# Graph-network kernel: four-step loop body, reordered ScalarE and VectorE step schedules, and the last pair's tail shared between two engines

A Trainium2 kernel in raw Bass, reviewed for correctness before it was run.

## The reference

~~~python
import numpy as np
import jax
import jax.numpy as jnp
def _softmax(x, axis=-1):
    return jax.nn.softmax(x, axis=axis)
def _gelu(x):
    return jax.nn.gelu(x, approximate=True)
def _silu(x):
    return jax.nn.silu(x)
def _sigmoid(x):
    return jax.nn.sigmoid(x)
def _layernorm(x, axis=-1, eps=1e-05):
    m = jnp.mean(x, axis=axis, keepdims=True)
    v = jnp.var(x, axis=axis, keepdims=True)
    return (x - m) / jnp.sqrt(v + eps)
def _scatter_add(tgt, idx, src, axis=0):
    return tgt.at[idx].add(src)
def _segment_sum(src, seg, n):
    return jax.ops.segment_sum(src, seg, n)
kernel_name = 'mk_adj_resnorm_d2_adj_r2_251bb5'
def setup_inputs(seed: int=0):
    np.random.seed(seed)
    _w = jnp.asarray
    def _rec_inputs():
        import jax
        import jax.numpy as jnp
        _gk = jax.random.key(seed)
        x = -0.0003929 + 0.9999 * jax.random.normal(jax.random.fold_in(_gk, 1), (64, 128, 256), jnp.float32)
        _a = jax.random.bernoulli(jax.random.fold_in(_gk, 2), 0.03125, (64, 128, 128))
        _a = jnp.logical_or(_a, jnp.eye(128, dtype=bool))
        _af = _a.astype(jnp.float32)
        _af = _af * jax.random.uniform(jax.random.fold_in(_gk, 3), (64, 128, 128), jnp.float32, 0.05, 1)
        adj = _af
        return (x, adj)
    x, adj = _rec_inputs()
    def _L0_gnn_setup():
        import jax, jax.numpy as jnp
        import numpy as np
        EPS = 1e-06
        key = jax.random.key(seed)
        k1, k2, k3 = jax.random.split(key, 3)
        B, N, F, O = (8, 2048, 256, 256)
        x = jax.random.normal(k1, (B, N, F), dtype=jnp.float32)
        adj = jax.random.uniform(k2, (B, N, N), dtype=jnp.float32)
        W = jax.random.normal(k3, (O, 2 * F), dtype=jnp.float32) * (1.0 / np.sqrt(2 * F))
        return {'x': x, 'adj': adj, 'W': W}
    _L0_gnn_all = _L0_gnn_setup()
    _L0_gnn_in = {k: v for k, v in _L0_gnn_all.items() if k in ('W',)}
    del _L0_gnn_all
    def _L1_gnn_setup():
        import jax, jax.numpy as jnp
        import numpy as np
        EPS_LN = 1e-05
        def hypergraph_conv(x, adj, W, b):
            N, C, _ = adj.shape
            H = (adj != 0).astype(x.dtype)
            w = adj.reshape(N, -1)[:, :C]
            xw = jnp.einsum('ncd,hd->nch', x, W)
            Dn = jnp.einsum('nce,ne->nc', H, w)
            Dn = jnp.where(Dn > 0, 1.0 / Dn, 0.0)
            Be = H.sum(axis=1)
            Be = jnp.where(Be > 0, 1.0 / Be, 0.0)
            m = Be[:, :, None] * jnp.einsum('nce,nch->neh', H, xw)
            out = Dn[:, :, None] * jnp.einsum('nce,neh->nch', H, m)
            return out + b
        def layer_norm(x, g, b):
            mu = jnp.mean(x, axis=-1, keepdims=True)
            var = jnp.var(x, axis=-1, keepdims=True)
            return (x - mu) * jax.lax.rsqrt(var + EPS_LN) * g + b
        key = jax.random.key(seed)
        ks = jax.random.split(key, 4)
        N, C, Din, Dh, Dout = (16, 512, 256, 512, 256)
        x = jax.random.normal(ks[0], (N, C, Din), dtype=jnp.float32)
        adj = jax.random.uniform(ks[1], (N, C, C), dtype=jnp.float32, minval=0.1, maxval=1.0)
        W1 = jax.random.normal(ks[2], (Dh, Din), dtype=jnp.float32) * (1.0 / np.sqrt(Din))
        b1 = jnp.zeros((Dh,), dtype=jnp.float32)
        gamma = jnp.ones((Dh,), dtype=jnp.float32)
        beta = jnp.zeros((Dh,), dtype=jnp.float32)
        W2 = jax.random.normal(ks[3], (Dout, Dh), dtype=jnp.float32) * (1.0 / np.sqrt(Dh))
        b2 = jnp.zeros((Dout,), dtype=jnp.float32)
        return {'x': x, 'adj': adj, 'W1': W1, 'b1': b1, 'gamma': gamma, 'beta': beta, 'W2': W2, 'b2': b2}
    _L1_gnn_all = _L1_gnn_setup()
    _L1_gnn_in = {k: v for k, v in _L1_gnn_all.items() if k in ('W1', 'b1', 'gamma', 'beta', 'W2', 'b2')}
    del _L1_gnn_all
    return {'x': x, 'adj': adj, 'L0_gnn_W': _L0_gnn_in['W'], 'L1_gnn_W1': _L1_gnn_in['W1'], 'L1_gnn_b1': _L1_gnn_in['b1'], 'L1_gnn_gamma': _L1_gnn_in['gamma'], 'L1_gnn_beta': _L1_gnn_in['beta'], 'L1_gnn_W2': _L1_gnn_in['W2'], 'L1_gnn_b2': _L1_gnn_in['b2']}
def reference(x, adj, L0_gnn_W, L1_gnn_W1, L1_gnn_b1, L1_gnn_gamma, L1_gnn_beta, L1_gnn_W2, L1_gnn_b2):
    import jax
    import jax.numpy as jnp
    def _L0_gnn_ref(x, adj, W):
        import jax, jax.numpy as jnp
        import numpy as np
        EPS = 1e-06
        deg = jnp.sum(adj, axis=-1, keepdims=True)
        agg = jnp.einsum('bij,bjf->bif', adj, x) / jnp.maximum(deg, EPS)
        cat = jnp.concatenate([x, agg], axis=2)
        out = jnp.einsum('bnf,of->bno', cat, W)
        return jax.nn.relu(out)
    def _L1_gnn_ref(x, adj, W1, b1, gamma, beta, W2, b2):
        import jax, jax.numpy as jnp
        import numpy as np
        EPS_LN = 1e-05
        def hypergraph_conv(x, adj, W, b):
            N, C, _ = adj.shape
            H = (adj != 0).astype(x.dtype)
            w = adj.reshape(N, -1)[:, :C]
            xw = jnp.einsum('ncd,hd->nch', x, W)
            Dn = jnp.einsum('nce,ne->nc', H, w)
            Dn = jnp.where(Dn > 0, 1.0 / Dn, 0.0)
            Be = H.sum(axis=1)
            Be = jnp.where(Be > 0, 1.0 / Be, 0.0)
            m = Be[:, :, None] * jnp.einsum('nce,nch->neh', H, xw)
            out = Dn[:, :, None] * jnp.einsum('nce,neh->nch', H, m)
            return out + b
        def layer_norm(x, g, b):
            mu = jnp.mean(x, axis=-1, keepdims=True)
            var = jnp.var(x, axis=-1, keepdims=True)
            return (x - mu) * jax.lax.rsqrt(var + EPS_LN) * g + b
        h = jax.nn.relu(hypergraph_conv(x, adj, W1, b1))
        h = layer_norm(h, gamma, beta)
        y = hypergraph_conv(h, adj, W2, b2)
        return y + x
    x = _layernorm(x + _L0_gnn_ref(x, adj, L0_gnn_W), axis=-1)
    x = _layernorm(x + _L1_gnn_ref(x, adj, L1_gnn_W1, L1_gnn_b1, L1_gnn_gamma, L1_gnn_beta, L1_gnn_W2, L1_gnn_b2), axis=-1)
    return x
_drawn_inputs = setup_inputs
def setup_inputs(seed=0):
    import zlib
    import numpy as np
    out = dict(_drawn_inputs(seed))
    spreads = {'L1_gnn_b1': (0.0, 0.1),
     'L1_gnn_gamma': (1.0, 0.2),
     'L1_gnn_beta': (0.0, 0.1),
     'L1_gnn_b2': (0.0, 0.1)}
    factors = {}
    for name, (base, spread) in spreads.items():
        noise = np.random.default_rng([zlib.crc32(name.encode()), seed]).standard_normal(out[name].shape)
        drawn = base * np.exp(spread * noise) if base else spread * noise
        out[name] = jnp.asarray(drawn.astype(out[name].dtype))
    for name, factor in factors.items():
        out[name] = (out[name] * factor).astype(out[name].dtype)
    return out
~~~

## The kernel before

This version passed the check below.

Parts that the change does not touch are left out, as marked.

~~~python
import concourse.bass as bass
from concourse import mybir
from contextlib import ExitStack
def gnn_hypergraph_kernel(nc: bass.Bass, x: bass.AP, adj: bass.AP, gnn_w: bass.AP, w1: bass.AP,
                          b1: bass.AP, gamma: bass.AP, beta: bass.AP, w2: bass.AP, b2: bass.AP,
                          out: bass.AP):
    fp32 = mybir.dt.float32
    fp32r = mybir.dt.float32r
    bf16 = mybir.dt.bfloat16
    ALU = mybir.AluOpType
    ACT = mybir.ActivationFunctionType
    AX = mybir.AxisListType
    GRAPHS, P, D = x.shape
    HID = w1.shape[0]
    KD = D // P
    KH = HID // P
    PAIRS = GRAPHS // 2
    EPS_DEG = 1e-6
    EPS_LN = 1e-5
    TINY = 1.17549435e-38
    STAT = D + 2
    x_d = x.rearrange("(n g) p d -> n p g d", g=2)
# ... lines 23 to 25 left out
    with ctx:
        def sb(name, shape, dt=fp32):
            return ctx.enter_context(nc.sbuf_tensor(name, shape, dt))
        def sem(name):
            return ctx.enter_context(nc.semaphore(name))
# ... lines 31 to 78 left out
        x1_b2 = sb("x1_b2", [P, 2, 2, D])
        u_t = [sb(f"u_t_{part}", [P, KD, 2, P], fp32r) for part in ("high", "low")]
        h = sb("h", [P, KH, 2, P])
        h_split = [sb(f"h_{part}", [P, KH, 2, P], fp32r) for part in ("high", "low")]
# ... lines 83 to 88 left out
        veps_h = sb("veps_h", [P, 2])
        rstd_h = sb("rstd_h", [P, 2])
        q_sb = sb("q_sb", [P, 2, D])
        q_split = [sb(f"q_{part}", [P, 2, D], fp32r) for part in ("high", "low")]
        pre2 = sb("pre2", [P, 2, 2, D])
        stats2 = sb("stats2", [P, 2, 6])
        mv2 = sb("mv2", [P, 2, 2])
        veps2 = sb("veps2", [P, 2])
        rstd2 = sb("rstd2", [P, 2, 2])
        shift2 = sb("shift2", [P, 2, 2])
        out_sb = sb("out_sb", [P, 2, 2, D])
        bank = [ctx.enter_context(nc.psum_tensor(f"bank{i}", [P, 512], fp32)) for i in range(8)]
        ps_adj_t = bank[0][:, 0:2 * P]
# ... lines 102 to 105 left out
        ps_y = [bank[3], bank[4]]
        ps_u_t = bank[5]
        ps_f = [bank[3][:, D:2 * D], bank[4][:, D:2 * D]]
        ps_z = [bank[6], bank[7]]
        ps_z_last = [bank[0], bank[2]]
        ps_q = [bank[6], bank[7]]
        s_w_in = [sem(f"w{i}_in") for i in range(3)]
        s_vectors_in = sem("vectors_in")
# ... lines 114 to 124 left out
        s_centred = sem("w2_centred")
        s_x_in = [sem(f"x_in{i}") for i in range(2)]
        s_adj_in = [sem(f"adj_in{i}") for i in range(2)]
        s_stored = [sem(f"stored{i}") for i in range(2)]
        s_sums = sem("sums_ready")
        s_safe = sem("safe_ready")
# ... lines 131 to 159 left out
        s_x1_b2 = sem("x1_b2_ready")
        s_u_ps = sem("u_in_psum")
        s_u_hi = sem("u_t_high_ready")
        s_u_t = sem("u_t_ready")
        s_z_ps = sem("z_in_psum")
# ... lines 165 to 173 left out
        s_var_h = sem("var_h_ready")
        s_veps_h = sem("veps_h_ready")
        s_rstd_h = sem("rstd_h_ready")
        s_q = sem("q_ready")
        s_q_hi = sem("q_high_ready")
        s_q_lo = sem("q_low_ready")
        s_f_ps = sem("f_in_psum")
        s_pre2 = sem("pre2_ready")
        s_stats2 = sem("stats2_ready")
        s_mv2 = sem("mv2_ready")
        s_veps2 = sem("veps2_ready")
        s_rstd2 = sem("rstd2_ready")
        s_shift2 = sem("shift2_ready")
        s_out = sem("out_ready")
        CONSTS = 10
        HIGH, LOW = 0, 1
        PASSES = ((HIGH, HIGH), (HIGH, LOW), (LOW, HIGH))
        H_ORDER = [[(HIGH, 0), (HIGH, 1), (LOW, 0), (LOW, 1)], [(HIGH, 2), (HIGH, 3)], [(LOW, 2), (LOW, 3)]]
        def nth(i, c, per=1, k=0):
            return 2 * per * i + (per * c + k + 1)
        def loads(i, c):
            return 16 * i + 16 * (c // 2 + 1)
        def run(eng, step):
            for t in range(4):
                step(0, t)
            with eng.Fori(2, PAIRS // 2 - 2) as i:
                step(i, 0)
                step(i, 1)
            for t in range(PAIRS - 4, PAIRS + 3):
                step(0, t)
        def is_step(i, c, t):
            return isinstance(i, int) and c == t
        def live(i, c):
            return not isinstance(i, int) or 0 <= c < PAIRS
        def is_drain(i, c):
            return isinstance(i, int) and c >= PAIRS
        def splits_q(i, c):
            return live(i, c) and not is_drain(i, c + 2)
        def is_last(i, c):
            return is_step(i, c, PAIRS - 1)
        def z_banks(i, c):
            return ps_z_last if is_last(i, c) else ps_z
        def later(i, c, least):
            return not isinstance(i, int) or c >= least
        def sum_squares(ops, eng, i, c):
            for b in range(2):
                eng.wait_ge(s_h_sq, nth(i, c, 2, b))
                ops.tensor_tensor(h_sq2[:, b], h_sq[:, 2 * b], h_sq[:, 2 * b + 1], ALU.add).then_inc(s_h_sq2, 1)
            eng.wait_ge(s_h_sq2, nth(i, c, 2, 1))
            ops.tensor_tensor(h_sq1[:, :], h_sq2[:, 0], h_sq2[:, 1], ALU.add).then_inc(s_h_sq1, 1)
        block = ctx.enter_context(nc.Block())
        @block.sync
        def _(sp):
            def load_adj(i, c):
                slot = c % 2
                if later(i, c, 2):
                    sp.wait_ge(s_prep, nth(i, c - 2, 2, 1))
                    sp.wait_ge(s_adj_n, nth(i, c - 2, 2, 1))
                sp.dma_start(adj_sb[:, slot], adj_d[2 * i + c]).then_inc(s_adj_in[slot], 16)
                for g in range(2):
                    row = adj_d[2 * i + c, 0:1, g, :].to_broadcast([P, P])
                    sp.dma_start(hub_sb[:, slot, g], row).then_inc(s_adj_in[slot], 16)
            def load_x(i, c):
                slot = c % 2
                if later(i, c, 2):
                    sp.wait_ge(s_pre1, nth(i, c - 2, 2, 1))
                sp.dma_start(x_sb[:, slot], x_d[2 * i + c]).then_inc(s_x_in[slot], 16)
            load_x(0, 0)
            sp.dma_start(w0_raw[:, :, :], gnn_w.rearrange("(b p) f -> p b f", p=P)).then_inc(s_w_in[0], 16)
            load_adj(0, 0)
            sp.dma_start(w1_raw[:, :, :], w1.rearrange("(b p) f -> p b f", p=P)).then_inc(s_w_in[1], 16)
            load_x(0, 1)
            load_adj(0, 1)
            with nc.allow_non_contiguous_dma(reason="three vectors of 512, once"):
                for col, vec in ((b1_col, b1), (gamma_col, gamma), (beta_col, beta)):
                    sp.dma_start(col[:, :], vec.rearrange("(k p) -> p k", p=P)).then_inc(s_vectors_in, 16)
            sp.dma_start(b2_rows[:, :], b2.rearrange("(a d) -> a d", a=1).to_broadcast([P, D])).then_inc(s_vectors_in, 16)
            sp.dma_start(w2_raw[:, :, :], w2.rearrange("(b p) f -> p b f", p=P)).then_inc(s_w_in[2], 16)
            load_adj(0, 2)
            def step(i, c):
                if live(i, c + 3):
                    load_adj(i, c + 3)
                if live(i, c + 2):
                    load_x(i, c + 2)
                if live(i, c - 3):
                    sp.wait_ge(s_out, nth(i, c - 3, 2, 1))
                    sp.dma_start(out_d[2 * i + (c - 3)], out_sb[:, (c - 3) % 2]).then_inc(s_stored[(c - 3) % 2], 16)
            run(sp, step)
            for slot in range(2):
                sp.wait_ge(s_stored[slot], 16 * (PAIRS // 2))
        @block.gpsimd
        def _(pool):
            nc.gpsimd.memset(ident[:, :], 0.0).then_inc(s_consts, 1)
            nc.gpsimd.memset(ident_ones[:, 0:P], 0.0).then_inc(s_consts, 1)
            nc.gpsimd.memset(ones_col[:, :], 1.0).then_inc(s_consts, 1)
            nc.gpsimd.memset(ident_ones[:, P:P + 2], 1.0).then_inc(s_consts, 1)
            nc.gpsimd.memset(minus_half[:, :], -0.5).then_inc(s_consts, 1)
            nc.gpsimd.memset(floors[:, 0:2], EPS_DEG).then_inc(s_consts, 1)
            nc.gpsimd.memset(floors[:, 2:4], TINY).then_inc(s_consts, 1)
            nc.gpsimd.memset(w2g[:, :, D:D + 2], 1.0).then_inc(s_consts, 1)
            pool.wait_ge(s_consts, 8)
            for m in (ident, ident_ones):
                nc.gpsimd.affine_select(out=m[:, 0:P], in_=m[:, 0:P], compare_op=ALU.not_equal, fill=1.0,
                                        base=0, pattern=[[-1, P]], channel_multiplier=1).then_inc(s_consts, 1)
            pool.wait_ge(s_consts, CONSTS)
# ... lines 279 to 281 left out
            def low_part(low, full, high, s_low):
                nc.gpsimd.tensor_tensor(low, full, high.bitcast(fp32), ALU.subtract).then_inc(s_low, 1)
            def widen(wide, col):
                nc.gpsimd.tensor_copy(wide[:, :, :], col[:, :].unsqueeze(2).to_broadcast([P, KH, P])).then_inc(s_wide, 1)
            def step(i, c):
                if live(i, c):
                    pool.wait_ge(s_adj_hi, nth(i, c))
                    slot = c % 2
                    low_part(adj_t_split[LOW][:, slot], adj_t[:, :], adj_t_split[HIGH][:, slot], s_adj_lo)
                if is_step(i, c, 0):
                    widen(gamma_wide, gamma_col)
                if live(i, c - 2):
                    inverse_root(i, c - 2, rstd_h[:, :], veps_h, s_veps_h, s_rstd_h)
                if splits_q(i, c - 2):
                    if later(i, c - 2, 1):
                        pool.wait_ge(s_f_ps, nth(i, c - 3, 2, 1))
                    for g in range(2):
                        pool.wait_ge(s_q_hi, nth(i, c - 2, 2, g))
                        low_part(q_split[LOW][:, g], q_sb[:, g], q_split[HIGH][:, g], s_q_lo)
                if is_step(i, c, 1):
                    pool.wait_ge(s_w_hi[2], 1)
                    low_part(w2c[LOW][:, :], w2g[:, :], w2c[HIGH][:, :], s_w_lo[2])
                if live(i, c - 3):
                    inverse_root(i, c - 3, rstd2[:, (c - 3) % 2], veps2, s_veps2, s_rstd2)
                if splits_q(i, c - 1):
                    pool.wait_ge(s_g_hi, nth(i, c - 1))
                    slot = (c - 1) % 2
                    low_part(g_split[LOW][:, slot], g_sb[:, slot], g_split[HIGH][:, slot], s_g_lo)
                if live(i, c):
                    inverse_root(i, c, rstd1[:, :], veps1, s_veps1, s_rstd1)
                if live(i, c - 1) and not is_last(i, c - 1):
                    sum_squares(nc.gpsimd, pool, i, c - 1)
                if live(i, c):
# ... lines 315 to 317 left out
                    if later(i, c, 2):
                        pool.wait_ge(s_pre2, nth(i, c - 2, 2, 1))
                    for g in range(2):
                        nc.gpsimd.tensor_tensor(x1_b2[:, c % 2, g], x1[:, g], b2_half[:, :], ALU.add)\
                            .then_inc(s_x1_b2, 1)
            pool.wait_ge(s_vectors_in, 16 * 4)
            widen(beta_wide, beta_col)
            run(pool, step)
        @block.scalar
        def _(act):
            def copy_adj_t(i, c):
                act.wait_ge(s_adj_ps, nth(i, c))
                if later(i, c, 1):
                    act.wait_ge(s_adj_lo, nth(i, c - 1))
                nc.scalar.activation(adj_t[:, :], ps_adj_t, ACT.Copy).then_inc(s_adj_t, 1)
                nc.scalar.activation(adj_t_split[HIGH][:, c % 2], ps_adj_t, ACT.Copy).then_inc(s_adj_hi, 1)
                nc.scalar.activation(edges_dn_t[:, :], ps_edn_t, ACT.Copy).then_inc(s_edn_t, 1)
            def scale_adj(i, c):
                act.wait_ge(s_recips, nth(i, c))
                for g in range(2):
                    nc.scalar.activation(adj_n[:, g], adj_sb[:, c % 2, g], ACT.Copy, scale=recips[:, g:g + 1])\
                        .then_inc(s_adj_n, 1)
            def scale_edges(i, c):
                act.wait_ge(s_be, nth(i, c))
                for g in range(2):
                    nc.scalar.activation(edges_be_t[:, g], ps_edges_t[:, g, 0:P], ACT.Copy, scale=be[:, g:g + 1])\
                        .then_inc(s_ebe_t, 1)
            def relu_h(i, c, b):
                act.wait_ge(s_z_ps, nth(i, c, KH, 2 * b + 1))
                for m in (2 * b, 2 * b + 1):
                    nc.scalar.activation(h[:, m], z_banks(i, c)[b][:, (m % 2) * 2 * P:(m % 2 + 1) * 2 * P],
                                         ACT.Relu, bias=b1_col[:, m:m + 1]).then_inc(s_h, 1)
                act.wait_ge(s_h, nth(i, c, KH, 2 * b + 1))
                part = slice(2 * b, 2 * b + 2)
                nc.scalar.activation(h_split[HIGH][:, part], h[:, part], ACT.Copy).then_inc(s_h_hi, 1)
            def square_h(b):
                part = slice(2 * b, 2 * b + 2)
                nc.scalar.activation(h_sq[:, part], h[:, part], ACT.Square).then_inc(s_h_sq, 1)
            def copy_w2():
                for j in range(2):
                    act.wait_ge(s_w_ps[2], j + 1)
                    nc.scalar.activation(w2t[:, 2 * j:2 * j + 2], bank[6 + j][:, :], ACT.Copy).then_inc(s_w2t, 1)
            def scale_w2():
                act.wait_ge(s_w2t, 2)
                for k in range(KH):
                    nc.scalar.activation(w2g[:, k, 0:D], w2t[:, k, :], ACT.Copy, scale=gamma_col[:, k:k + 1])\
                        .then_inc(s_w2g, 1)
            def copy_x_t(i, c):
                act.wait_ge(s_x_ps, nth(i, c))
                nc.scalar.activation(x_t[HIGH][:, :], ps_x_t[:, :], ACT.Copy).then_inc(s_x_hi, 1)
            def high_parts(n, parts, banks):
                for k in range(KD):
                    act.wait_ge(s_w_ps[n], k + 1)
                    nc.scalar.activation(parts[HIGH][:, k], banks[k][:, :], ACT.Copy).then_inc(s_w_hi[n], 1)
            def step(i, c):
                if live(i, c - 1):
                    act.wait_ge(s_u_ps, nth(i, c - 1))
                    nc.scalar.activation(u_t[HIGH][:, :], ps_u_t[:, :], ACT.Copy).then_inc(s_u_hi, 1)
                if splits_q(i, c - 1):
                    if later(i, c - 1, 2):
                        act.wait_ge(s_f_ps, nth(i, c - 3, 2, 1))
                    slot = (c - 1) % 2
                    nc.scalar.activation(g_split[HIGH][:, slot], g_sb[:, slot], ACT.Copy).then_inc(s_g_hi, 1)
                if live(i, c):
                    for g in range(2):
                        act.wait_ge(s_y_ps, nth(i, c, 2, g))
                        nc.scalar.activation(yb[HIGH][:, g], ps_y[g][:, D:2 * D], ACT.Copy).then_inc(s_yb_hi, 1)
                if is_step(i, c, 0):
                    copy_adj_t(0, 0)
                    scale_edges(0, 0)
                    copy_w2()
                if is_step(i, c, 1):
                    act.wait_ge(s_centred, 1)
                    nc.scalar.activation(w2c[HIGH][:, :], w2g[:, :], ACT.Copy).then_inc(s_w_hi[2], 1)
                if splits_q(i, c - 2):
                    if later(i, c - 2, 1):
                        act.wait_ge(s_f_ps, nth(i, c - 3, 2, 1))
                    for g in range(2):
                        act.wait_ge(s_q, nth(i, c - 2, 2, g))
                        nc.scalar.activation(q_split[HIGH][:, g], q_sb[:, g], ACT.Copy).then_inc(s_q_hi, 1)
                if live(i, c):
                    act.wait_ge(s_g_ps, nth(i, c))
                    nc.scalar.activation(g_sb[:, c % 2], ps_g, ACT.Copy).then_inc(s_g, 1)
                if live(i, c + 1):
                    copy_x_t(i, c + 1)
                    scale_adj(i, c + 1)
                if is_step(i, c, 0):
                    scale_w2()
                if live(i, c - 1):
                    relu_h(i, c - 1, 0)
                    relu_h(i, c - 1, 1)
                    square_h(0)
                    square_h(1)
                if live(i, c + 1):
                    copy_adj_t(i, c + 1)
                    scale_edges(i, c + 1)
                if live(i, c - 3):
                    act.wait_ge(s_shift2, nth(i, c - 3))
                    if later(i, c - 3, 2):
                        act.wait_ge(s_stored[(c - 3) % 2], loads(i, c - 5))
                    for g in range(2):
                        nc.scalar.activation(out_sb[:, (c - 3) % 2, g], pre2[:, (c - 3) % 2, g], ACT.Identity,
                                             bias=shift2[:, (c - 3) % 2, g:g + 1],
                                             scale=rstd2[:, (c - 3) % 2, g:g + 1]).then_inc(s_out, 1)
            copy_x_t(0, 0)
            high_parts(0, wab, ps_y)
            scale_adj(0, 0)
            high_parts(1, w1t, ps_z)
            act.wait_ge(s_vectors_in, 16 * 4)
            run(act, step)
        @block.vector
        def _(dve):
            def low_part(parts, full, s_high, s_low, value):
                dve.wait_ge(s_high, value)
                nc.vector.tensor_tensor(parts[LOW][:, :], full, parts[HIGH][:, :].bitcast(fp32), ALU.subtract)\
                    .then_inc(s_low, 1)
            def low_parts(n, parts, banks):
                for k in range(KD):
                    dve.wait_ge(s_w_hi[n], k + 1)
                    nc.vector.tensor_tensor(parts[LOW][:, k], banks[k][:, :], parts[HIGH][:, k].bitcast(fp32),
                                            ALU.subtract).then_inc(s_w_lo[n], 1)
            def centre_w2():
                dve.wait_ge(s_beta_ps, 1)
                nc.vector.tensor_copy(beta_w2[:, :], bank[7][:, 0:D]).then_inc(s_beta_w2, 1)
                dve.wait_ge(s_sum_ps, 1)
                dve.wait_ge(s_w2g, KH)
                nc.vector.scalar_tensor_tensor(
                    out=w2g[:, :, 0:D], in0=bank[6][:, 0:D].unsqueeze(1).to_broadcast([P, KH, D]), scalar=-1.0 / HID,
                    in1=w2g[:, :, 0:D], op0=ALU.mult, op1=ALU.add).then_inc(s_centred, 1)
            def sum_adj(i, c):
                slot = c % 2
                a = adj_sb[:, slot]
                dve.wait_ge(s_adj_in[slot], 3 * loads(i, c))
                nc.vector.tensor_reduce(sums[:, 0:2], a, AX.X, ALU.add).then_inc(s_sums, 1)
                for g in range(2):
                    nc.vector.scalar_tensor_tensor(
                        out=picked[:, g], in0=adj_sb[:, slot, g], scalar=0.0, in1=hub_sb[:, slot, g],
                        op0=ALU.not_equal, op1=ALU.mult, accum_out=sums[:, 2 + g:3 + g]).then_inc(s_sums, 1)
                if later(i, c, 1):
                    dve.wait_ge(s_adj_ps, nth(i, c - 1))
                nc.vector.tensor_scalar(edges[:, :], a, 0.0, None, ALU.not_equal).then_inc(s_prep, 1)
            def invert_sums(i, c):
                dve.wait_ge(s_sums, nth(i, c, 3, 2))
                nc.vector.tensor_tensor(safe[:, :], sums[:, :], floors[:, :], ALU.max).then_inc(s_safe, 1)
                dve.wait_ge(s_safe, nth(i, c))
                if later(i, c, 1):
                    dve.wait_ge(s_adj_n, nth(i, c - 1, 2, 1))
                nc.vector.reciprocal(recips[:, :], safe[:, :]).then_inc(s_recips, 1)
            def scale_edges(i, c):
                dve.wait_ge(s_recips, nth(i, c))
                nc.vector.scalar_tensor_tensor(out=dn[:, :], in0=sums[:, 2:4], scalar=0.0, in1=recips[:, 2:4],
                                               op0=ALU.is_gt, op1=ALU.mult).then_inc(s_dn, 1)
                dve.wait_ge(s_dn, nth(i, c))
                nc.vector.tensor_tensor(edges_dn[:, :], edges[:, :], dn[:, :].unsqueeze(2).to_broadcast([P, 2, P]),
                                        ALU.mult).then_inc(s_prep, 1)
            def invert_counts(i, c):
                dve.wait_ge(s_adj_ps, nth(i, c))
                nc.vector.tensor_scalar(counts[:, :], ps_edges_t[:, :, P], 1.0, None, ALU.max).then_inc(s_counts, 1)
                dve.wait_ge(s_counts, nth(i, c))
                nc.vector.reciprocal(be[:, :], counts[:, :]).then_inc(s_be, 1)
            def gather(i, c, pre, stats, s_pre, s_stats):
                for g in range(2):
                    dve.wait_ge(s_pre, nth(i, c, 2, g))
                    nc.vector.bn_stats(stats[:, g], pre[:, g]).then_inc(s_stats, 1)
                dve.wait_ge(s_stats, nth(i, c, 2, 1))
            def merge(i, c, stats, mv, veps, s_mv, s_veps):
                for g in range(2):
                    nc.vector.bn_aggr(mv[:, g], stats[:, g]).then_inc(s_mv, 1)
                dve.wait_ge(s_mv, nth(i, c, 2, 1))
                nc.vector.tensor_scalar(veps[:, :], mv[:, :, 1], EPS_LN, None, ALU.add).then_inc(s_veps, 1)
            def low_h(i, c, b):
                dve.wait_ge(s_h_hi, nth(i, c, 2, b))
                part = slice(2 * b, 2 * b + 2)
                nc.vector.tensor_tensor(h_split[LOW][:, part], h[:, part], h_split[HIGH][:, part].bitcast(fp32),
                                        ALU.subtract).then_inc(s_h_lo, 1)
            def low_yb(i, c, g):
                dve.wait_ge(s_yb_hi, nth(i, c, 2, g))
                nc.vector.tensor_tensor(yb[LOW][:, g], ps_y[g][:, D:2 * D], yb[HIGH][:, g].bitcast(fp32),
                                        ALU.subtract).then_inc(s_yb, 1)
            def scale_q(i, c, g):
                nc.vector.scalar_tensor_tensor(
                    out=q_sb[:, g], in0=ps_q[g][:, 0:D], scalar=rstd_h[:, g:g + 1], in1=beta_w2[:, :],
                    op0=ALU.mult, op1=ALU.add).then_inc(s_q, 1)
            def add_residual(i, c):
                dve.wait_ge(s_x1_b2, nth(i, c, 2, 1))
                if later(i, c, 2):
                    dve.wait_ge(s_out, nth(i, c - 2, 2, 1))
                for g in range(2):
                    dve.wait_ge(s_f_ps, nth(i, c, 2, g))
                    nc.vector.scalar_tensor_tensor(
                        out=pre2[:, c % 2, g], in0=x1_b2[:, c % 2, g], scalar=2.0, in1=ps_f[g],
                        op0=ALU.mult, op1=ALU.add).then_inc(s_pre2, 1)
                gather(i, c, pre2[:, c % 2], stats2, s_pre2, s_stats2)
            def low_u(i, c):
                low_part(u_t, ps_u_t[:, :], s_u_hi, s_u_t, nth(i, c))
            def step(i, c):
                if live(i, c):
                    low_yb(i, c, 0)
                if live(i, c - 2):
                    dve.wait_ge(s_rstd_h, nth(i, c - 2))
                    if splits_q(i, c - 3) and later(i, c - 2, 1):
                        dve.wait_ge(s_q_lo, nth(i, c - 3, 2, 1))
                    elif is_drain(i, c - 1):
                        dve.wait_ge(s_f_ps, nth(i, c - 3, 2, 1))
                    scale_q(i, c - 2, 0)
                if live(i, c):
                    low_yb(i, c, 1)
                if live(i, c - 2):
                    scale_q(i, c - 2, 1)
                if is_step(i, c, 0):
                    invert_counts(0, 0)
                    sum_adj(0, 1)
                    invert_sums(0, 1)
                if live(i, c - 3):
                    merge(i, c - 3, stats2, mv2, veps2, s_mv2, s_veps2)
                if live(i, c + 1):
                    scale_edges(i, c + 1)
                if live(i, c):
                    dve.wait_ge(s_x_in[c % 2], loads(i, c))
                    for g in range(2):
                        dve.wait_ge(s_p_ps, nth(i, c, 2, g))
                        nc.vector.scalar_tensor_tensor(
                            out=pre1[:, g], in0=ps_y[g][:, 0:D], scalar=0.0, in1=x_sb[:, c % 2, g],
                            op0=ALU.max, op1=ALU.add).then_inc(s_pre1, 1)
                    gather(i, c, pre1, stats1, s_pre1, s_stats1)
                if live(i, c + 1):
                    low_part(x_t, ps_x_t[:, :], s_x_hi, s_x_t, nth(i, c + 1))
                if live(i, c):
                    merge(i, c, stats1, mv1, veps1, s_mv1, s_veps1)
                if live(i, c - 3):
                    dve.wait_ge(s_rstd2, nth(i, c - 3))
                    nc.vector.scalar_tensor_tensor(out=shift2[:, (c - 3) % 2], in0=mv2[:, :, 0], scalar=-1.0,
                                                   in1=rstd2[:, (c - 3) % 2],
                                                   op0=ALU.mult, op1=ALU.mult).then_inc(s_shift2, 1)
                if live(i, c - 1):
                    low_h(i, c - 1, 0)
                if is_step(i, c, 0):
                    dve.wait_ge(s_vectors_in, 16 * 4)
                    nc.vector.tensor_scalar(b2_half[:, :], b2_rows[:, :], 0.5, None, ALU.mult).then_inc(s_b2_half, 1)
                if live(i, c):
                    dve.wait_ge(s_rstd1, nth(i, c))
                    if later(i, c, 1):
                        dve.wait_ge(s_x1_b2, nth(i, c - 1, 2, 1))
                    for g in range(2):
                        nc.vector.tensor_scalar(x1[:, g], pre1[:, g], mv1[:, g, 0:1], rstd1[:, g:g + 1],
                                                ALU.subtract, ALU.mult).then_inc(s_x1, 1)
                if live(i, c - 1):
                    low_h(i, c - 1, 1)
                if live(i, c + 1):
                    invert_counts(i, c + 1)
                if is_last(i, c - 1):
                    sum_squares(nc.vector, dve, i, c - 1)
                if live(i, c - 2) and not is_last(i, c - 1):
                    add_residual(i, c - 2)
                if live(i, c + 2):
                    sum_adj(i, c + 2)
                if is_last(i, c):
                    low_u(i, c)
                if live(i, c - 1):
                    dve.wait_ge(s_q_ps, nth(i, c - 1))
                    for g in range(2):
                        nc.vector.tensor_copy(hsum[:, g], ps_q[g][:, D:D + 3:2]).then_inc(s_hsum, 1)
                if live(i, c + 2):
                    invert_sums(i, c + 2)
                if live(i, c - 1):
                    dve.wait_ge(s_hsum, nth(i, c - 1, 2, 1))
                    nc.vector.scalar_tensor_tensor(out=mean_sq[:, :], in0=hsum[:, :, 0], scalar=1.0 / HID ** 2,
                                                   in1=hsum[:, :, 0], op0=ALU.mult, op1=ALU.mult).then_inc(s_mean_sq, 1)
                    dve.wait_ge(s_mean_sq, nth(i, c - 1))
                    nc.vector.scalar_tensor_tensor(out=var_h[:, :], in0=hsum[:, :, 1], scalar=1.0 / HID,
                                                   in1=mean_sq[:, :], op0=ALU.mult, op1=ALU.subtract).then_inc(s_var_h, 1)
                    dve.wait_ge(s_var_h, nth(i, c - 1))
                    nc.vector.tensor_scalar(veps_h[:, :], var_h[:, :], 0.0, EPS_LN, ALU.max, ALU.add).then_inc(s_veps_h, 1)
                if is_last(i, c - 1):
                    add_residual(i, c - 2)
                if is_step(i, c, 0):
                    centre_w2()
                if live(i, c) and not is_last(i, c):
                    low_u(i, c)
            dve.wait_ge(s_consts, CONSTS)
# ... lines 598 to 602 left out
            low_parts(1, w1t, ps_z)
            run(dve, step)
        @block.tensor
        def _(pe):
# ... lines 607 to 633 left out
            def turn_x(i, c):
                slot = c % 2
                pe.wait_ge(s_x_in[slot], loads(i, c))
                if later(i, c, 1):
                    pe.wait_ge(s_x_t, nth(i, c - 1))
                for g in range(2):
                    for k in range(KD):
                        last = nc.tensor.transpose(ps_x_t[:, (g * KD + k) * P:(g * KD + k + 1) * P],
                                                   x_sb[:, slot, g, k * P:(k + 1) * P], ident[:, :])
                last.then_inc(s_x_ps, 1)
            def turn_adj(i, c):
# ... lines 645 to 655 left out
            def product(dst, blocks, left, right, added=False):
                for n, (a, b) in enumerate(PASSES):
                    for k in range(blocks):
                        last = mm(dst, left(a, k), right(b, k), start=(n == 0 and k == 0 and not added),
                                  stop=(n == len(PASSES) - 1 and k == blocks - 1), skip_group_check=added)
                return last
            def move_u(i, c):
                pe.wait_ge(s_g, nth(i, c))
                for g in range(2):
                    pe.wait_ge(s_x1, nth(i, c, 2, g))
                    for k in range(KD):
                        last = mm(ps_u_t[:, (k * 2 + g) * P:(k * 2 + g + 1) * P], x1[:, g, k * P:(k + 1) * P],
                                  g_sb[:, c % 2, g, :], start=True, stop=True)
                last.then_inc(s_u_ps, 1)
            def step(i, c):
                if live(i, c):
                    pe.wait_ge(s_x_t, nth(i, c))
                    for g in range(2):
                        if later(i, c, 1):
                            pe.wait_ge(s_pre1, nth(i, c - 1, 2, g))
                        if later(i, c, 3):
                            pe.wait_ge(s_pre2, nth(i, c - 3, 2, g))
                        last = product(ps_y[g][:, :], KD, lambda a, k: x_t[a][:, g, k, :], lambda b, k: wab[b][:, k, :])
                        last.then_inc(s_y_ps, 1)
# ... lines 680 to 699 left out
                if live(i, c - 1):
# ... lines 701 to 704 left out
                    if later(i, c - 1, 1) and z_banks(i, c - 1) is ps_z:
                        pe.wait_ge(s_q, nth(i, c - 2, 2, 1))
                    for m in range(KH):
                        last = product(z_banks(i, c - 1)[m // 2][:, (m % 2) * 2 * P:(m % 2 + 1) * 2 * P], KD,
                                       lambda a, k: w1t[a][:, k, m * P:(m + 1) * P], lambda b, k: u_t[b][:, k])
                        last.then_inc(s_z_ps, 1)
                if splits_q(i, c - 2):
# ... lines 712 to 720 left out
                if live(i, c - 1):
                    if is_step(i, c, 1):
                        pe.wait_ge(s_w_lo[2], 1)
                    for order in H_ORDER:
                        if is_last(i, c) and order is H_ORDER[1]:
                            move_u(i, c)
                        for g in range(2):
                            if is_drain(i, c) and order is H_ORDER[0]:
                                pe.wait_ge(s_q, nth(i, c - 2, 2, g))
                            if g == 1 and order is H_ORDER[0]:
                                pe.wait_ge(s_h, nth(i, c - 1, KH, KH - 1))
# ... lines 732 to 744 left out
                if is_drain(i, c) and live(i, c - 2):
                    for g in range(2):
                        pe.wait_ge(s_q, nth(i, c - 2, 2, g))
                        if live(i, c - 3):
                            pe.wait_ge(s_pre2, nth(i, c - 3, 2, g))
                        mm(ps_f[g], g_sb[:, c % 2, g, :], q_sb[:, g, :], start=True, stop=True).then_inc(s_f_ps, 1)
            turn_x(0, 0)
            turn_w0()
# ... lines 753 to 755 left out
_INS = ['x', 'adj', 'L0_gnn_W', 'L1_gnn_W1', 'L1_gnn_b1', 'L1_gnn_gamma', 'L1_gnn_beta', 'L1_gnn_W2', 'L1_gnn_b2']
_OUTS = [((64, 128, 256), 'float32')]
def kernel(**inputs):
# ... lines 759 to 764 left out
    for name in _INS:
        a = _np.ascontiguousarray(inputs[name])
        arrays[f"in_{name}_dram"] = a
        args.append(nc.dram_tensor(f"in_{name}_dram", a.shape, _mybir.dt.from_np(a.dtype), kind="ExternalInput").ap())
    for i, (shape, dtype) in enumerate(_OUTS):
        dt = _mybir.dt.from_np(_np.dtype(dtype))
        args.append(nc.dram_tensor(f"out_{i}_dram", shape, dt, kind="ExternalOutput").ap())
# ... lines 772 to 776 left out
~~~

## The change

The main loop now unrolls four pipeline steps per trip instead of two, with all semaphore targets and DRAM indices expressed through one `UNROLL` constant. ScalarE takes the high part of `u` at the end of its own step, ahead of the older pair's output. VectorE issues both `scale_q` halves together, does `shift2` after the `x1` and `low_h` work, and delays one statistics pass in the drain. For the last pair, ScalarE and VectorE each normalise one graph, so the final store can start sooner.

~~~diff
--- before.py
+++ after.py
@@ -188,18 +188,19 @@
         CONSTS = 10
         HIGH, LOW = 0, 1
         PASSES = ((HIGH, HIGH), (HIGH, LOW), (LOW, HIGH))
         H_ORDER = [[(HIGH, 0), (HIGH, 1), (LOW, 0), (LOW, 1)], [(HIGH, 2), (HIGH, 3)], [(LOW, 2), (LOW, 3)]]
+        UNROLL = 4
         def nth(i, c, per=1, k=0):
-            return 2 * per * i + (per * c + k + 1)
+            return UNROLL * per * i + (per * c + k + 1)
         def loads(i, c):
-            return 16 * i + 16 * (c // 2 + 1)
+            return UNROLL // 2 * 16 * i + 16 * (c // 2 + 1)
         def run(eng, step):
             for t in range(4):
                 step(0, t)
-            with eng.Fori(2, PAIRS // 2 - 2) as i:
-                step(i, 0)
-                step(i, 1)
+            with eng.Fori(4 // UNROLL, (PAIRS - 4) // UNROLL) as i:
+                for c in range(UNROLL):
+                    step(i, c)
             for t in range(PAIRS - 4, PAIRS + 3):
                 step(0, t)
         def is_step(i, c, t):
             return isinstance(i, int) and c == t
@@ -228,17 +229,17 @@
                 slot = c % 2
                 if later(i, c, 2):
                     sp.wait_ge(s_prep, nth(i, c - 2, 2, 1))
                     sp.wait_ge(s_adj_n, nth(i, c - 2, 2, 1))
-                sp.dma_start(adj_sb[:, slot], adj_d[2 * i + c]).then_inc(s_adj_in[slot], 16)
-                for g in range(2):
-                    row = adj_d[2 * i + c, 0:1, g, :].to_broadcast([P, P])
+                sp.dma_start(adj_sb[:, slot], adj_d[UNROLL * i + c]).then_inc(s_adj_in[slot], 16)
+                for g in range(2):
+                    row = adj_d[UNROLL * i + c, 0:1, g, :].to_broadcast([P, P])
                     sp.dma_start(hub_sb[:, slot, g], row).then_inc(s_adj_in[slot], 16)
             def load_x(i, c):
                 slot = c % 2
                 if later(i, c, 2):
                     sp.wait_ge(s_pre1, nth(i, c - 2, 2, 1))
-                sp.dma_start(x_sb[:, slot], x_d[2 * i + c]).then_inc(s_x_in[slot], 16)
+                sp.dma_start(x_sb[:, slot], x_d[UNROLL * i + c]).then_inc(s_x_in[slot], 16)
             load_x(0, 0)
             sp.dma_start(w0_raw[:, :, :], gnn_w.rearrange("(b p) f -> p b f", p=P)).then_inc(s_w_in[0], 16)
             load_adj(0, 0)
             sp.dma_start(w1_raw[:, :, :], w1.rearrange("(b p) f -> p b f", p=P)).then_inc(s_w_in[1], 16)
@@ -256,9 +257,9 @@
                 if live(i, c + 2):
                     load_x(i, c + 2)
                 if live(i, c - 3):
                     sp.wait_ge(s_out, nth(i, c - 3, 2, 1))
-                    sp.dma_start(out_d[2 * i + (c - 3)], out_sb[:, (c - 3) % 2]).then_inc(s_stored[(c - 3) % 2], 16)
+                    sp.dma_start(out_d[UNROLL * i + (c - 3)], out_sb[:, (c - 3) % 2]).then_inc(s_stored[(c - 3) % 2], 16)
             run(sp, step)
             for slot in range(2):
                 sp.wait_ge(s_stored[slot], 16 * (PAIRS // 2))
         @block.gpsimd
@@ -369,11 +370,8 @@
                 for k in range(KD):
                     act.wait_ge(s_w_ps[n], k + 1)
                     nc.scalar.activation(parts[HIGH][:, k], banks[k][:, :], ACT.Copy).then_inc(s_w_hi[n], 1)
             def step(i, c):
-                if live(i, c - 1):
-                    act.wait_ge(s_u_ps, nth(i, c - 1))
-                    nc.scalar.activation(u_t[HIGH][:, :], ps_u_t[:, :], ACT.Copy).then_inc(s_u_hi, 1)
                 if splits_q(i, c - 1):
                     if later(i, c - 1, 2):
                         act.wait_ge(s_f_ps, nth(i, c - 3, 2, 1))
                     slot = (c - 1) % 2
@@ -410,13 +408,16 @@
                     square_h(1)
                 if live(i, c + 1):
                     copy_adj_t(i, c + 1)
                     scale_edges(i, c + 1)
+                if live(i, c):
+                    act.wait_ge(s_u_ps, nth(i, c))
+                    nc.scalar.activation(u_t[HIGH][:, :], ps_u_t[:, :], ACT.Copy).then_inc(s_u_hi, 1)
                 if live(i, c - 3):
                     act.wait_ge(s_shift2, nth(i, c - 3))
                     if later(i, c - 3, 2):
                         act.wait_ge(s_stored[(c - 3) % 2], loads(i, c - 5))
-                    for g in range(2):
+                    for g in range(1 if is_last(i, c - 3) else 2):
                         nc.scalar.activation(out_sb[:, (c - 3) % 2, g], pre2[:, (c - 3) % 2, g], ACT.Identity,
                                              bias=shift2[:, (c - 3) % 2, g:g + 1],
                                              scale=rstd2[:, (c - 3) % 2, g:g + 1]).then_inc(s_out, 1)
             copy_x_t(0, 0)
@@ -493,12 +494,13 @@
             def low_yb(i, c, g):
                 dve.wait_ge(s_yb_hi, nth(i, c, 2, g))
                 nc.vector.tensor_tensor(yb[LOW][:, g], ps_y[g][:, D:2 * D], yb[HIGH][:, g].bitcast(fp32),
                                         ALU.subtract).then_inc(s_yb, 1)
-            def scale_q(i, c, g):
-                nc.vector.scalar_tensor_tensor(
-                    out=q_sb[:, g], in0=ps_q[g][:, 0:D], scalar=rstd_h[:, g:g + 1], in1=beta_w2[:, :],
-                    op0=ALU.mult, op1=ALU.add).then_inc(s_q, 1)
+            def scale_q(i, c):
+                for g in range(2):
+                    nc.vector.scalar_tensor_tensor(
+                        out=q_sb[:, g], in0=ps_q[g][:, 0:D], scalar=rstd_h[:, g:g + 1], in1=beta_w2[:, :],
+                        op0=ALU.mult, op1=ALU.add).then_inc(s_q, 1)
             def add_residual(i, c):
                 dve.wait_ge(s_x1_b2, nth(i, c, 2, 1))
                 if later(i, c, 2):
                     dve.wait_ge(s_out, nth(i, c - 2, 2, 1))
@@ -506,9 +508,8 @@
                     dve.wait_ge(s_f_ps, nth(i, c, 2, g))
                     nc.vector.scalar_tensor_tensor(
                         out=pre2[:, c % 2, g], in0=x1_b2[:, c % 2, g], scalar=2.0, in1=ps_f[g],
                         op0=ALU.mult, op1=ALU.add).then_inc(s_pre2, 1)
-                gather(i, c, pre2[:, c % 2], stats2, s_pre2, s_stats2)
             def low_u(i, c):
                 low_part(u_t, ps_u_t[:, :], s_u_hi, s_u_t, nth(i, c))
             def step(i, c):
                 if live(i, c):
@@ -518,13 +519,13 @@
                     if splits_q(i, c - 3) and later(i, c - 2, 1):
                         dve.wait_ge(s_q_lo, nth(i, c - 3, 2, 1))
                     elif is_drain(i, c - 1):
                         dve.wait_ge(s_f_ps, nth(i, c - 3, 2, 1))
-                    scale_q(i, c - 2, 0)
+                    scale_q(i, c - 2)
                 if live(i, c):
                     low_yb(i, c, 1)
-                if live(i, c - 2):
-                    scale_q(i, c - 2, 1)
+                if is_last(i, c - 2):
+                    gather(i, c - 3, pre2[:, (c - 3) % 2], stats2, s_pre2, s_stats2)
                 if is_step(i, c, 0):
                     invert_counts(0, 0)
                     sum_adj(0, 1)
                     invert_sums(0, 1)
@@ -543,33 +544,39 @@
                 if live(i, c + 1):
                     low_part(x_t, ps_x_t[:, :], s_x_hi, s_x_t, nth(i, c + 1))
                 if live(i, c):
                     merge(i, c, stats1, mv1, veps1, s_mv1, s_veps1)
+                if live(i, c - 1):
+                    low_h(i, c - 1, 0)
+                if is_step(i, c, 0):
+                    dve.wait_ge(s_vectors_in, 16 * 4)
+                    nc.vector.tensor_scalar(b2_half[:, :], b2_rows[:, :], 0.5, None, ALU.mult).then_inc(s_b2_half, 1)
+                if live(i, c):
+                    dve.wait_ge(s_rstd1, nth(i, c))
+                    if later(i, c, 1):
+                        dve.wait_ge(s_x1_b2, nth(i, c - 1, 2, 1))
+                    for g in range(2):
+                        nc.vector.tensor_scalar(x1[:, g], pre1[:, g], mv1[:, g, 0:1], rstd1[:, g:g + 1],
+                                                ALU.subtract, ALU.mult).then_inc(s_x1, 1)
+                if live(i, c - 1):
+                    low_h(i, c - 1, 1)
                 if live(i, c - 3):
                     dve.wait_ge(s_rstd2, nth(i, c - 3))
                     nc.vector.scalar_tensor_tensor(out=shift2[:, (c - 3) % 2], in0=mv2[:, :, 0], scalar=-1.0,
                                                    in1=rstd2[:, (c - 3) % 2],
                                                    op0=ALU.mult, op1=ALU.mult).then_inc(s_shift2, 1)
-                if live(i, c - 1):
-                    low_h(i, c - 1, 0)
-                if is_step(i, c, 0):
-                    dve.wait_ge(s_vectors_in, 16 * 4)
-                    nc.vector.tensor_scalar(b2_half[:, :], b2_rows[:, :], 0.5, None, ALU.mult).then_inc(s_b2_half, 1)
-                if live(i, c):
-                    dve.wait_ge(s_rstd1, nth(i, c))
-                    if later(i, c, 1):
-                        dve.wait_ge(s_x1_b2, nth(i, c - 1, 2, 1))
-                    for g in range(2):
-                        nc.vector.tensor_scalar(x1[:, g], pre1[:, g], mv1[:, g, 0:1], rstd1[:, g:g + 1],
-                                                ALU.subtract, ALU.mult).then_inc(s_x1, 1)
-                if live(i, c - 1):
-                    low_h(i, c - 1, 1)
+                if is_last(i, c - 3):
+                    dve.wait_ge(s_stored[(c - 3) % 2], loads(i, c - 5))
+                    dve.wait_ge(s_out, nth(i, c - 4, 2, 1))
+                    nc.vector.tensor_scalar(out_sb[:, (c - 3) % 2, 1], pre2[:, (c - 3) % 2, 1], mv2[:, 1, 0:1],
+                                            rstd2[:, (c - 3) % 2, 1:2], ALU.subtract, ALU.mult).then_inc(s_out, 1)
                 if live(i, c + 1):
                     invert_counts(i, c + 1)
                 if is_last(i, c - 1):
                     sum_squares(nc.vector, dve, i, c - 1)
                 if live(i, c - 2) and not is_last(i, c - 1):
                     add_residual(i, c - 2)
+                    gather(i, c - 2, pre2[:, c % 2], stats2, s_pre2, s_stats2)
                 if live(i, c + 2):
                     sum_adj(i, c + 2)
                 if is_last(i, c):
                     low_u(i, c)
~~~

## The check

The check is the build for the chip, then a run in the instruction-level simulator with its race detector on. The run must end, and the outputs must be finite and agree with the reference within bounds. The ways it can end:

A. it passes
B. a data race: two accesses to the same memory (SBUF, PSUM or DRAM) that nothing orders, a PSUM bank conflict among them
C. a semaphore race: a wait that different increments can meet, or an increment or clear that is not ordered with a wait and can change what the wait sees
D. deadlock or hang: instructions wait on each other for ever, whether the build finds the cycle, the simulator stops, or the run times out
E. NaN or inf turns up in an output or on the way
F. wrong values: finite, but they differ from the reference by more than the check allows
G. a read of memory that was never written or still holds another tile's data, or an access out of bounds
H. the build refuses the kernel: no space, an operand or instruction that the hardware rules do not allow, or a check of the builder such as low-precision accumulation
I. the chip stops the program with an error

## The review, before the run

**Loop and counts.** `PAIRS` is 32. The old loop ran i = 2..13 with two steps, so t = 4..27. The new one is `Fori(1, 7)` with four steps, so again t = 4..27. The step is t = 4i + c. `nth` gives 4·per·i + per·c + k + 1 = per·t + k + 1. `loads` gives 32i + 16(c//2 + 1) = 16(t//2 + 1), and Python's floor keeps that right for negative c. Slots use `c % 2`, and 4 is even, so parity holds. The visible DRAM indices all became `UNROLL * i + …`. The largest in the loop is 4·6+3+3 = 30, and the smallest store index is 4−3 = 1.

**ScalarE: `u_t[HIGH]` against the output.** Only two items swap: the copy for pair c and the output of c−3. The copy waits `s_u_ps(c)`, from `move_u`, which needs `s_g(c)` and `s_x1(c)`. Neither depends on `s_out(c-3)`. The waiters on that value are the SP store in step c and `add_residual(c-1)` in VectorE's step c+1, so no cycle forms. `s_u_hi(c)` no longer implies that output c−3 is finished. The next writer of that `pre2` slot waits `s_out` explicitly, and the later `shift2` and `rstd2` writes follow from it. For `u_t` itself, `s_u_ps(c)` still follows the z products of c−1 in PE order.

**`scale_q` before `low_yb(…, 1)`.** Both halves share the `q_sb` reuse wait, which comes before either. `s_q(c-2, 1)` no longer implies that bank 4's upper half has been read by `low_yb(c, 1)`. The f product writes that half later. It comes after the product that consumes `yb`, which must wait `s_yb` and appears to sit in the omitted PE lines before z. The z products that wait `s_q` use banks 6 and 7 only.

**`shift2` moved.** Where pair c is live, Pool computes `rstd2(c-3)` before `rstd1(c)`, so the wait cannot block there. `mv2` and `veps2` are next written by `merge` in the following step, still after this wait.

**`gather` split.** Steps up to 31 gather straight after `add_residual`. Step 32 runs `add_residual(30)` late without it. Step 33 runs `gather(30)` under `is_last(i, c - 2)`, then `merge(30)`, then `add_residual(31)` and `gather(31)`. Each pair is gathered once and in order, and `gather` ends on the `s_stats` wait.

**Last pair on two engines.** This deserves the least trust, because `s_out` now has two incrementers.
- ScalarE brings it to 62 after pair 30 and adds one for pair 31, g = 0. VectorE adds the other.
- VectorE first waits `nth(i, c - 4, 2, 1)` = 2·30+2 = 62, so its increment cannot satisfy SP's earlier wait for 62. No wait asks for 63, and SP's wait for 64 needs both engines.
- `out_sb[:, 1, 1]` is free: `loads(0, 29)` = 16·15 = 240, which is fifteen stores of the odd slot, through pair 29.
- The operands are ordered by `s_pre2` in `gather`, `s_mv` in `merge` and `s_rstd2` just above. The Trainium skill's VectorE page says same-engine program order does not make a read after write safe, and these waits supply the order.
- ScalarE's output of pair 30 needs only `shift2(30)` and `s_stored[0]`, so VectorE's wait for 62 is met.
- `(pre2 - mean) * rstd` equals ScalarE's `pre2 * rstd + shift`. The `[P, 1]` scalar shapes match the existing `x1` call.

**Remaining doubts.** The wider body makes more distinct register-held wait values per engine. Omitted PE lines could hold a literal factor of two, but the visible PE waits, apart from the one-time `s_w_lo[2]` wait for 1, all go through `nth` and `loads`. A very strict race detector might dislike the unordered last two increments of `s_out`. Several DMAs already share `s_adj_in` with a wait only on the full sum.

Chances: A 88%, B 3%, C 3%, D 2%, E 0.5%, F 1%, G 0.5%, H 1.5%, I 0.5%.
Forecast: A

## The result

The version passed the check.

## An earlier try

An earlier version of this change failed with a semaphore race:

~~~text
SemaphoreRace: DVE (I-2259) increments semaphore 186:out_ready from 62 to 63 and is not ordered after SP (I-263)'s wait for it >= 62, which can be met by Activation (I-1210) (incremented it to 61), Activation (I-1211) (incremented it to 62) and also by Activation (I-1210) (incremented it to 61) and this update: on hardware the wait may pass after either.
~~~

From that version to this one:

~~~diff
--- before.py
+++ after.py
@@ -560,18 +560,19 @@
                 if live(i, c - 1):
                     low_h(i, c - 1, 1)
                 if live(i, c - 3):
                     dve.wait_ge(s_rstd2, nth(i, c - 3))
                     nc.vector.scalar_tensor_tensor(out=shift2[:, (c - 3) % 2], in0=mv2[:, :, 0], scalar=-1.0,
                                                    in1=rstd2[:, (c - 3) % 2],
                                                    op0=ALU.mult, op1=ALU.mult).then_inc(s_shift2, 1)
                 if is_last(i, c - 3):
                     dve.wait_ge(s_stored[(c - 3) % 2], loads(i, c - 5))
+                    dve.wait_ge(s_out, nth(i, c - 4, 2, 1))
                     nc.vector.tensor_scalar(out_sb[:, (c - 3) % 2, 1], pre2[:, (c - 3) % 2, 1], mv2[:, 1, 0:1],
                                             rstd2[:, (c - 3) % 2, 1:2], ALU.subtract, ALU.mult).then_inc(s_out, 1)
                 if live(i, c + 1):
                     invert_counts(i, c + 1)
                 if is_last(i, c - 1):
                     sum_squares(nc.vector, dve, i, c - 1)
                 if live(i, c - 2) and not is_last(i, c - 1):
                     add_residual(i, c - 2)
                     gather(i, c - 2, pre2[:, c % 2], stats2, s_pre2, s_stats2)
~~~

## Which parts matter

Each of these was run through the same check:

- the change without its part at lines 232 to 240 (from `sp.dma_start(adj_sb[:, slot], adj_d[2 * i + c]).then_inc(s_adj_in[slot`) of the kernel before: gave wrong values ("output 0 (64, 128, 256): relative error 1.216e+00 (under 2e-2 is asked for); farthest at (37, 24, 213): 3.149970293045044 for -3.620412826538086")
- the change without its part at lines 260 to 414 (from `sp.dma_start(out_d[2 * i + (c - 3)], out_sb[:, (c - 3) % 2]).then_inc(`) of the kernel before: was refused by the build ("IndexError: For AP AP { tensor: Py(0x7fa2396fe160), offset: Int(0), ap: BoxedI64Pairs([[65536, 32], [256, 128], [32768, 2], [1, 256]]), const_val: None, runtime_checks: RuntimeChecks(None), dep_tracking_offset: None }, index RuntimeValue(val=BinaryOp(left=RuntimeValue(val=BinaryOp(left=RuntimeValue(val=RegisterHandles(handles=(RegisterHandle(name="SP_SP_run_fori_102_i_snap_105", engine=SP),)), min_val=1, max_val=6, guaranteed_mod_val=0, out_of_modulus=1), right=RuntimeValue(val=2, min_val=2, max_val=2, guaranteed_mod_val=0, out_of_modulus=2), op=mult), m")
- the change without its part at lines 547 to 572 (from `if live(i, c - 3):`) of the kernel before: read memory that it had not written, or went out of bounds ("RuntimeError: Attempt to read data for sbuf tensor stats2 (id: 79) accessed memory that's uninitialized")

## Why

**The shared `s_out` count.** This is the riskiest place, and the earlier try decides it. After pair 30, ScalarE has brought `s_out` to 62. For pair 31, ScalarE adds one (`range(1 if is_last(i, c - 3) else 2)`) and VectorE adds the other.

SP's wait before storing pair 30 is `sp.wait_ge(s_out, nth(i, c - 3, 2, 1))`, which is 62. Without its own wait on `s_out`, VectorE could add to 61 and meet that 62 before ScalarE had written the second graph of pair 30. The earlier version failed with exactly that `SemaphoreRace`.

The present version adds `dve.wait_ge(s_out, nth(i, c - 4, 2, 1))`, also 62. VectorE's increment now comes after both of pair 30's. The last two increments stay unordered with each other, but the only wait above 62 is SP's for 64, which needs both. The detector accepted this.

**The new wait cannot block.** VectorE's `shift2` for pair 30 stands in its step 33, and ScalarE's output of pair 30 waits only for that and for `s_stored[0]`. VectorE's wait for 62 stands later, in its step 34.

**The output slot.** VectorE's tail writes `out_sb[:, 1, 1]` after `dve.wait_ge(s_stored[(c - 3) % 2], loads(i, c - 5))`. The value is 240, which is fifteen stores of the odd slot, the last being pair 29. Without this line VectorE's write would not be visibly ordered after that store (not run).

**Counts and indices.** `Fori(4 // UNROLL, (PAIRS - 4) // UNROLL)` gives i = 1 to 6, and the build message shows the same `min_val=1, max_val=6`. Steps are t = 4i + c, from 4 to 27. `nth` and `loads` then yield the same targets per step as before.

The DMA indices must follow the new stride. With the loads left at `2 * i + c`, the run gave wrong values, farthest in graph 37, pair 18. The x of pair 18 is requested in trip 4 at c = 0, where the old formula reads pair 10. The counts do not notice such a slip.

With the store index left at `2 * i + (c - 3)`, the first step of trip 1 would name −1, and the build refused the kernel. The message is cut off, so the value −1 is worked out here.

**The split `gather`.** `merge` waits for no statistics itself; the wait on `s_stats` is the last line of `gather`. So each `gather` must precede its `merge` in VectorE's order.
- In ordinary steps it follows `add_residual`.
- For pair 30, `add_residual` runs late in step 32, and `gather` runs in step 33 under `is_last(i, c - 2)`, ahead of `merge`.
- With the later part left out, the ordinary call was gone and `stats2` was read uninitialised.

**The moved `u_t` copy.** On ScalarE the copy for pair c now precedes the output of pair c−3. `move_u` needs `s_g` and `s_x1` of pair c, and neither waits for that output. The next user of the `pre2` slot still waits on `s_out` in `add_residual`.

**`scale_q` and `shift2`.** Both `scale_q` halves sit behind the same waits as the first half did. `shift2` keeps its wait on `s_rstd2`, and `mv2` is rewritten only by the next step's `merge`.

**Not settled.** No run isolates the `u_t` move, the `scale_q` grouping or the `shift2` move. The left-out runs that covered the first and the last of these stopped for other reasons. Some PE lines are left out, so the ordering of the f product rests on the clean pass.

## On a chip

The pass shows one run ending in order and within bounds; it does not show that the new schedule is faster on a chip, and nothing printed measures that. The Trainium skill's VectorE page says that program order alone does not make a same-engine read after write safe on silicon; in the new VectorE tail the code supplies waits on `s_pre2`, `s_mv` and `s_rstd2` for its operands.

## The review in hindsight

The forecast was right. The deciding step was "VectorE first waits `nth(i, c - 4, 2, 1)` = 2·30+2 = 62, so its increment cannot satisfy SP's earlier wait for 62." The earlier try fails at exactly that place when the wait is missing, so the review named the line that carries the result.

The index and count work also held up: the left-out loads and store indices each broke the kernel, and the review had checked both ends of the range, 30 and 1.

One of the closing doubts did not come true. "A very strict race detector might dislike the unordered last two increments of `s_out`" reopens a question the review had already closed with "No wait asks for 63, and SP's wait for 64 needs both engines." On `gather`, the review checked order and number but did not say that `merge` has no wait of its own on `s_stats`, which is why that order matters.

## What to carry to other kernels

When a second engine begins to increment a semaphore that one engine used to own, list every wait on it with its value. Make the newcomer wait until the earlier values are complete, since otherwise its increment can meet a wait meant for the other engine. When an unroll factor changes, change the DRAM indices with the semaphore targets: a stale load index can pass every wait and give wrong values. When a helper that contains a wait is moved out of its caller, check that each consumer still comes after it.
